# A change to a kernel

A Trainium2 kernel in Tile for eight cores. Each change is traced through the code before it is run; then its result is given, and at the end why.

## The inputs

From the reference program:

~~~python
kernel_name = 'mk_adaln_d1_jaxref_r4_6be65d'
~~~

The reference program's inputs, by name, type and shape, before any split over the cores:

~~~text
L0_attn_x: bfloat16 [2, 2048, 256]
L0_attn_Wq: bfloat16 [256, 256]
L0_attn_Wk: bfloat16 [256, 256]
L0_attn_Wv: bfloat16 [256, 256]
L0_attn_Wo: bfloat16 [256, 256]
L0_ffn_w1s: bfloat16 [256, 1024]
L0_ffn_w2s: bfloat16 [256, 1024]
L0_ffn_w3s: bfloat16 [1024, 256]
L0_ffn_W1: bfloat16 [8, 256, 1024]
L0_ffn_W2: bfloat16 [8, 256, 1024]
L0_ffn_W3: bfloat16 [8, 1024, 256]
L0_ffn_Wg: bfloat16 [256, 8]
L0_c: bfloat16 [2, 256]
L0_wmod: bfloat16 [256, 1536]
~~~

## The kernel

This version passes the check below.

~~~python
import numpy as np
import concourse.bass as bass
from concourse import mybir
from concourse.libnrt import PhysicalAddress, get_dma_mask_from_physical, logical_to_physical_core_id
F32 = mybir.dt.float32
F32R = mybir.dt.float32r
BF = mybir.dt.bfloat16
I32 = mybir.dt.int32
AF = mybir.ActivationFunctionType
OP = mybir.AluOpType
AX = mybir.AxisListType
PSUM = bass.MemoryType.PSUM
C = 64
NE = 8
WB = 6
NWARM = 8
SHIFT = 43.0
CAP = SHIFT + 70.0
def input_shard_spec():
    return {"L0_c": ("core_a", None)}
def kernel(tc, ins, outs):
    nc = tc.nc
    V, A, G, T, SY = nc.vector, nc.scalar, nc.gpsimd, nc.tensor, nc.sync
    mm = T.matmul
    x_d = ins["L0_attn_x"][:, :, :].rearrange("b s d -> (b s) d")
    out_d = outs[0][:, :, :].rearrange("b s d -> (b s) d")
    pid = nc.partition_id()
    with (
        tc.tile_pool(name="const", bufs=1) as cp,
        tc.tile_pool(name="wts", bufs=1) as wp,
        tc.tile_pool(name="work", bufs=1) as kp,
        tc.tile_pool(name="ps", bufs=1, space=PSUM) as pp,
        tc.tile_pool(name="tmp", bufs=2) as at,
    ):
        def bank(i, shape, dtype=F32):
            return pp.tile(shape, dtype, name=f"b{i}", tag=f"b{i}", bufs=1)
        rot = {"m": 0, "s": 0}
        def mbank(shape, dtype=F32):
            rot["m"] += 1
            return bank(6 + rot["m"] % 2, shape, dtype)
        def sbank(shape, dtype=F32, n=4):
            rot["s"] += 1
            return bank((0, 1, 2, 3, 5)[rot["s"] % n], shape, dtype)
        ak_cm = tc.tile_pool(name="akeep", bufs=1)
        ak = ak_cm.__enter__()
        xt = kp.tile([128, 5, 256], BF, name="xt")
        halo = ((pid * 4 + 31) % 32) * 128
        cT = cp.tile([128, 2], BF, name="cT")
        wmod = ak.tile([128, 2, 1536], BF, name="wmod")
        wmod_d = ins["L0_wmod"][:, :].rearrange("(k p) d -> p k d", p=128)
        flag = cp.tile([128, 1], F32, name="flag")
        wg = cp.tile([128, 2, 8], BF, name="wg")
        wnat = {n: ak.tile([128, 2, 256], BF, name="nat" + n) for n in ("Wq", "Wk", "Wv", "Wo")}
        flag_t = nc.inline_tensor(np.repeat(np.array([[0.0], [1], [1], [1], [0], [1], [1], [1]], np.float32), 128, 1))
        def load_w(eng, n):
            eng.dma_start(wnat[n][:], ins["L0_attn_" + n][:, :].rearrange("(k p) d -> p k d", p=128))
        x_own = x_d[bass.ds(pid * 512, 512), :].rearrange("(n p) d -> p n d", p=128)
        A.dma_start(cT[:], ins["L0_c"][:, :].rearrange("o (k p) -> p (o k)", p=128))
        SY.dma_start(xt[:, 0, :], x_d[bass.ds(halo, 128), :])
        SY.dma_start(xt[:, 1, :], x_own[:, 0, :])
        A.dma_start(wmod[:, :, 0:512], wmod_d[:, :, 0:512])
        load_w(SY, "Wk")
        load_w(SY, "Wq")
        SY.dma_start(xt[:, 2:5, :], x_own[:, 1:4, :])
        load_w(SY, "Wv")
        SY.dma_start(flag[:], flag_t[bass.ds(pid, 1), :].rearrange("a p -> p a"))
        load_w(SY, "Wo")
        SY.dma_start(wmod[:, :, 512:1536], wmod_d[:, :, 512:1536])
        SY.dma_start(wg[:], ins["L0_ffn_Wg"][:, :].rearrange("(k p) e -> p k e", p=128))
        w1, w2, w3 = [], [], []
        def load_ffn(e, pool):
            w1.append(pool.tile([128, 2, 1024], BF, name=f"w1_{e}"))
            w2.append(pool.tile([128, 2, 1024], BF, name=f"w2_{e}"))
            w3.append(pool.tile([128, 8, 256], BF, name=f"w3_{e}"))
            if e == 0:
                a, b, c = ins["L0_ffn_w1s"][:, :], ins["L0_ffn_w2s"][:, :], ins["L0_ffn_w3s"][:, :]
            else:
                a, b, c = (ins["L0_ffn_" + n][e - 1, :, :] for n in ("W1", "W2", "W3"))
            SY.dma_start(w1[e][:], a.rearrange("(k p) n -> p k n", p=128))
            SY.dma_start(w2[e][:], b.rearrange("(k p) n -> p k n", p=128))
            SY.dma_start(w3[e][:], c.rearrange("(k p) n -> p k n", p=128))
        ET = mybir.EngineType
        manual = tc.manual_schedule(engines={ET.PE, ET.Activation, ET.DVE, ET.Pool})
        manual.__enter__()
        ones = cp.tile([128, 128], F32, name="ones")
        V.memset(ones[:], 1.0)
        warm = cp.tile([128, 1], F32, name="warm")
        A.activation(warm[:], ones[:, 0:1], AF.Exp)
        wsrc = cp.tile([128, 512], BF, name="wsrc")
        V.memset(wsrc[:], 0.0)
        identb = cp.tile([128, 128], BF, name="identb")
        G.affine_select(identb[:], ones[:], [[1, 128]], OP.is_equal, 0.0, base=0, channel_multiplier=-1)
        identf = cp.tile([128, 128], F32, name="identf")
        G.affine_select(identf[:], ones[:], [[1, 128]], OP.is_equal, 0.0, base=0, channel_multiplier=-1)
        pio = cp.tile([128, 2], I32, name="pio")
        G.iota(pio[:], [[0, 2]], base=0, channel_multiplier=1)
        V.tensor_scalar(pio[:], pio[:], 4, 1, OP.logical_shift_right, OP.bitwise_and)
        eo = cp.tile([128, 2], F32, name="eo")
        V.tensor_copy(eo[:, 1:2], pio[:, 1:2])
        V.tensor_scalar(eo[:, 0:1], pio[:, 0:1], -1.0, 1.0, OP.mult, OP.add)
        nhalf = cp.tile([128, 5], F32, name="nhalf")
        G.memset(nhalf[:], -0.5)
        maskU = cp.tile([128, 2, 128], mybir.dt.int8, name="maskU")
        G.affine_select(maskU[:], ones[:].unsqueeze(1).to_broadcast([128, 2, 128]), [[0, 2], [-1, 128]], OP.is_gt, 0.0, base=0, channel_multiplier=1)
        gbc = kp.tile([128, 2, 256], F32, name="gbc")
        x2 = kp.tile([128, 4, 256], F32, name="x2")
        h2n = kp.tile([128, 4, 256], BF, name="h2n")
        h2Th = kp.tile([128, 2, 512], BF, name="h2Th")
        oh = kp.tile([128, 4, 8], BF, name="oh")
        S = kp.tile([128, 4, NE * C], BF, name="S")
        outt = kp.tile([128, 4, 256], BF, name="outt")
        slot = kp.tile([128, 4], F32, name="slot")
        posv = kp.tile([128, 4], F32, name="posv")
        rc = kp.tile([128, 4, 16], F32, name="rc")
        acts = kp.tile([128, 2, 8, 256], BF, name="acts")
        V1 = ak.tile([128, 5, 16, 32], F32, name="V1")
        Dv = ak.tile([128, 4, 16, 32], F32, name="Dv")
        q_eo = ak.tile([128, 2, 4, 2, 128], F32, name="q_eo")
        kT = ak.tile([128, 2, 640], F32, name="kT")
        wps = bank(4, [128, 512])
        for _ in range(NWARM):
            mm(wps[:], wsrc[:, 0:128], wsrc[:], start=True, stop=True)
        Ub = cp.tile([128, 128], BF, name="Ub")
        G.affine_select(Ub[:], ones[:], [[1, 128]], OP.is_gt, 0.0, base=0, channel_multiplier=-1)
        onesb = cp.tile([128, 128], BF, name="onesb")
        G.memset(onesb[:], 1.0)
        iotap = cp.tile([128, NE // 2], F32, name="iotap")
        G.iota(iotap[:], [[128, NE // 2]], base=0, channel_multiplier=1, allow_small_or_imprecise_dtypes=True)
        iota8 = cp.tile([128, NE], F32, name="iota8")
        G.iota(iota8[:], [[1, NE]], base=0, channel_multiplier=0, allow_small_or_imprecise_dtypes=True)
        iotar = cp.tile([128, NE * C], F32, name="iotar")
        G.iota(iotar[:], [[1, NE * C]], base=0, channel_multiplier=0, allow_small_or_imprecise_dtypes=True)
        G.memset(Dv[:, 1:4, :, 16:32], 0.0)
        G.memset(V1[:, 1:5, :, 16:32], 1.0)
        def filler(n, i):
            wps = bank(i, [128, 512])
            for _ in range(n):
                mm(wps[:], wsrc[:, 0:128], wsrc[:], start=True, stop=True)
        st = ak.tile([128, 5, 6], F32, name="st")
        mv = ak.tile([128, 5, 2], F32, name="mv")
        rs = ak.tile([128, 5], F32, name="rs")
        xn = ak.tile([128, 5, 256], F32, name="xn")
        def stats(i):
            V.bn_stats(st[:, i, :], xt[:, i, :])
            V.bn_aggr(mv[:, i, :], st[:, i, :])
        def rstd(lo, hi):
            V.tensor_scalar(rs[:, lo:hi], mv[:, lo:hi, 1], 1e-5, None, OP.add)
            G.tensor_tensor(rs[:, lo:hi], rs[:, lo:hi], nhalf[:, lo:hi], OP.pow)
        def norm(lo, hi):
            for i in range(lo, hi):
                V.tensor_scalar(xn[:, i, :], xt[:, i, :], mv[:, i, 0:1], rs[:, i : i + 1], OP.subtract, OP.mult)
        cf = cp.tile([128, 2], F32, name="cf")
        ce = cp.tile([128, 2], F32, name="ce")
        sc = cp.tile([128, 2], F32, name="sc")
        s3 = cp.tile([128, 2, 3], BF, name="s3")
        sr = cp.tile([128, 2], F32, name="sr")
        V.tensor_scalar(cf[:], cT[:], -80.0, None, OP.max)
        A.activation(ce[:], cf[:], AF.Exp, scale=-1.0)
        V.tensor_scalar(ce[:], ce[:], 1.0, None, OP.add)
        V.reciprocal(ce[:], ce[:])
        V.bn_stats(st[:, 0, :], xt[:, 0, :])
        V.tensor_tensor(sc[:], cf[:], ce[:], OP.mult)
        V.bn_aggr(mv[:, 0, :], st[:, 0, :])
        V.tensor_copy(s3[:, :, 0], sc[:])
        V.bn_stats(st[:, 1, :], xt[:, 1, :])
        V.tensor_tensor(sr[:], sc[:], s3[:, :, 0], OP.subtract)
        V.bn_aggr(mv[:, 1, :], st[:, 1, :])
        V.tensor_copy(s3[:, :, 1], sr[:])
        rstd(0, 2)
        V.tensor_tensor(sr[:], sr[:], s3[:, :, 1], OP.subtract)
        V.tensor_copy(s3[:, :, 2], sr[:])
        mod12 = kp.tile([128, 12], F32, name="mod12")
        def mods(m0, m1, mps):
            for m in range(m0, m1):
                for fh in range(2):
                    for kh in range(2):
                        mm(mps[:, 2 * (m - m0) + fh, :], wmod[:, kh, m * 256 + fh * 128 : m * 256 + fh * 128 + 128], s3[:, kh, :], start=kh == 0, stop=kh == 1)
            V.tensor_reduce(mod12[:, 2 * m0 : 2 * m1], mps[:], AX.X, OP.add)
        SA, CA, SB, CB = ((lambda k, m=m: mod12[:, 2 * m + k : 2 * m + k + 1]) for m in (0, 1, 3, 4))
        WT = {}
        def wtrans(n, wps):
            nat = wnat[n]
            for kh in range(2):
                for o2 in range(2):
                    T.transpose(wps[:, kh, o2 * 128 : o2 * 128 + 128], nat[:, o2, kh * 128 : kh * 128 + 128], identb[:])
            WT[n] = kp.tile([128, 2, 256], BF, name="T" + n)
            A.copy(WT[n][:], wps[:])
        hl = {}
        def hT_mm(lo, hi, hps):
            for kh in range(2):
                for i in range(lo, hi):
                    T.transpose(hps[kh][:, (i - lo) * 128 : (i - lo) * 128 + 128], xn[:, i, kh * 128 : kh * 128 + 128], identf[:])
        def hT_ev(lo, hi, hps):
            n = (hi - lo) * 128
            hf = ak.tile([128, 2, n], F32, name="hf", tag="hf", bufs=2)
            hh = ak.tile([128, 2, n], BF, name="hh", tag="hh", bufs=2)
            hlo = ak.tile([128, 2, n], BF, name="hlo", tag="hlo", bufs=2)
            A.activation(hf[:, 0], hps[0], AF.Identity, bias=SA(0), scale=CA(0))
            V.tensor_scalar(hf[:, 1], hps[1], CA(1), SA(1), OP.mult, OP.add)
            G.tensor_copy(hh[:, 0], hf[:, 0])
            A.copy(hh[:, 1], hf[:, 1])
            V.tensor_tensor(hlo[:, 0], hf[:, 0], hh[:, 0], OP.subtract)
            V.tensor_tensor(hlo[:, 1], hf[:, 1], hh[:, 1], OP.subtract)
            hl[lo] = [(0, hh[:, 0]), (1, hh[:, 1]), (0, hlo[:, 0]), (1, hlo[:, 1])]
        def kq_mm(lo, hi, t, ps):
            for a, nm in enumerate(("Wk", "Wq")):
                for z, (kh, w) in enumerate(hl[lo]):
                    mm(ps[a], WT[nm][:, kh, t * 128 : t * 128 + 128], w, start=z == 0, stop=z == 3)
        def kq_ev(lo, hi, t, ps):
            c0 = max(lo, 1)
            psv = ps[1][:, (c0 - lo) * 128 :].rearrange("p (c q) -> p c q", q=128)
            V.tensor_scalar(q_eo[:, t, c0 - 1 : hi - 1, 1, :], psv, eo[:, 1:2], None, OP.mult)
            A.copy(kT[:, t, lo * 128 : hi * 128], ps[0])
            A.activation(q_eo[:, t, c0 - 1 : hi - 1, 0, :], psv, AF.Copy, scale=eo[:, 0:1])
        def v_mm(lo, hi, ps):
            for i in range(lo, hi):
                for z, (kh, w) in enumerate(hl[lo]):
                    mm(ps[:, i - lo, :], w[:, (i - lo) * 128 : (i - lo) * 128 + 128], WT["Wv"][:, kh, :], start=z == 0, stop=z == 3)
        def v_ev(lo, hi, ps, part=2):
            for i in range(lo, hi):
                if part == 1:
                    if i:
                        (V if i % 2 else G).tensor_tensor(Dv[:, i - 1, :, 0:16], V1[:, i, :, 0:16], V1[:, i - 1, :, 0:16], OP.subtract)
                    continue
                psv = ps[:, i - lo, :].rearrange("p (h d) -> p h d", d=16)
                if i == 0:
                    A.activation(V1[:, 0, :, 0:16], psv, AF.Copy, scale=flag[:, 0:1])
                else:
                    A.copy(V1[:, i, :, 0:16], psv)
                    if part == 2:
                        (V if i % 2 else G).tensor_tensor(Dv[:, i - 1, :, 0:16], V1[:, i, :, 0:16], V1[:, i - 1, :, 0:16], OP.subtract)
        OTs, P_, Sc, ch = {}, {}, {}, {}
        order = (0, 1, 2, 3, 4)
        def scores(g):
            c, t = divmod(g, 2)
            Sb = Sc[g] = [bank(order[(4 * g + j) % 5], [128, 2, 2, 128]) for j in range(4)]
            for w in range(2):
                for j in range(4):
                    r = slice(32 * j, 32 * j + 32)
                    mm(Sb[j][:, w], kT[r, t, (c + w) * 128 : (c + w) * 128 + 128], q_eo[r, t, c], start=True, stop=True)
        def soft(g, after=None, before_exp=None):
            Sb = Sc.pop(g)
            P_[g] = []
            PP = [[ak.tile([128, 2, 2, 128], F32, name=n, tag=n, bufs=4) for n in ("P", "PL")] for _ in range(2)]
            for j in range(4):
                b = Sb[j]
                V.copy_predicated(b[:, 1], maskU[:], b[:, 0])
                A.activation(PP[j // 2][0][:, j % 2], b[:, 1], AF.Relu, bias=CAP, scale=-0.25)
                if j == 1 and after:
                    after()
            if before_exp:
                before_exp()
            for P, PL in PP:
                A.activation(P[:], P[:], AF.Exp, bias=CAP - SHIFT, scale=-1.0)
                G.affine_select(PL[:], P[:], [[0, 2], [0, 2], [1, 128]], OP.is_ge, 0.0, base=0, channel_multiplier=-1)
                P_[g].append((P, PL))
        def pv(g):
            c, t = divmod(g, 2)
            if t == 0:
                OTs[c] = bank(5, [128, 4, 128])
            OT = OTs[c]
            for par in range(2):
                for z in range(2):
                    for j in range(4):
                        h = 8 * t + 2 * j + par
                        P = P_[g][j // 2][z]
                        mm(OT[32 * j : 32 * j + 32, 2 * t + par, :], (V1, Dv)[z][:, c, h, :], P[:, j % 2, par, :], start=z == 0, stop=z == 1, tile_position=(0, 32 * j), skip_group_check=True)
        def stA1(c):
            o32 = ch[c, "o32"] = at.tile([128, 4, 128], F32, name="o32", tag="o32", bufs=2)
            A.copy(o32[:], OTs[c][:])
        def stA2(c):
            oT = ch[c, "oT"] = mbank([128, 4, 4, 32])
            for u in range(4):
                T.transpose(oT[:, u], ch[c, "o32"][:, u, :], identf[:])
        def stA3(c):
            oT = ch[c, "oT"]
            V.tensor_scalar(rc[:, c, :].rearrange("p (u j) -> p u j", u=4), oT[:, :, :, 16], 1e-35, None, OP.max)
            V.reciprocal(rc[:, c, :], rc[:, c, :])
            on = ch[c, "on"] = at.tile([128, 16, 16], F32, name="on", tag="on", bufs=2)
            V.tensor_tensor(on[:], oT[:].rearrange("p u j d -> p (u j) d")[:, :, 0:16], rc[:, c, :].unsqueeze(2).to_broadcast([128, 16, 16]), OP.mult)
        def stA4(c):
            oTT = ch[c, "oTT"] = mbank([128, 2, 128])
            for k in range(2):
                T.transpose(oTT[:, k, :], ch[c, "on"][:].rearrange("p h d -> p (h d)")[:, k * 128 : k * 128 + 128], identf[:])
        def stB1(c):
            onh = at.tile([128, 2, 128], BF, name="onh", tag="onh", bufs=2)
            onl = at.tile([128, 2, 128], BF, name="onl", tag="onl", bufs=2)
            A.copy(onh[:], ch[c, "oTT"][:])
            V.tensor_tensor(onl[:], ch[c, "oTT"][:], onh[:], OP.subtract)
            ch[c, "ohl"] = (onh, onl)
        def stB2(c):
            xp = ch[c, "xp"] = mbank([128, 256])
            for z in range(4):
                mm(xp[:], ch[c, "ohl"][z // 2][:, z % 2, :], WT["Wo"][:, z % 2, :], start=z == 0, stop=z == 3)
        def stB3(c):
            xg = at.tile([128, 256], F32, name="xg", tag="xg", bufs=2)
            V.tensor_tensor(xg[:], ch[c, "xp"][:], gbc[:, 0, :], OP.mult)
            G.tensor_tensor(x2[:, c, :], xg[:], xt[:, c + 1, :], OP.add)
        def stB4(c):
            st2 = at.tile([128, 6], F32, name="st2", tag="st2", bufs=2)
            mv2 = ch[c, "mv2"] = at.tile([128, 2], F32, name="mv2", tag="mv2", bufs=2)
            r2 = ch[c, "r2"] = at.tile([128, 1], F32, name="r2", tag="r2", bufs=2)
            V.bn_stats(st2[:], x2[:, c, :])
            V.bn_aggr(mv2[:], st2[:])
            V.tensor_scalar(r2[:], mv2[:, 1:2], 1e-5, None, OP.add)
            G.tensor_tensor(r2[:], r2[:], nhalf[:, 0:1], OP.pow)
        def stC1(c):
            hn = ch[c, "hn"] = at.tile([128, 256], F32, name="hn", tag="hn", bufs=2)
            V.tensor_scalar(hn[:], x2[:, c, :], ch[c, "mv2"][:, 0:1], ch[c, "r2"][:, 0:1], OP.subtract, OP.mult)
            G.tensor_copy(h2n[:, c, :], hn[:])
        def stC2(c):
            tps = ch[c, "tps"] = mbank([128, 2, 128])
            for kh in range(2):
                T.transpose(tps[:, kh, :], ch[c, "hn"][:, kh * 128 : kh * 128 + 128], identf[:])
        def stC3(c):
            hnT = ch[c, "hnT"] = at.tile([128, 2, 128], F32, name="hnT", tag="hnT", bufs=2)
            tps = ch[c, "tps"]
            A.copy(hnT[:], tps[:])
            cs = slice(c * 128, c * 128 + 128)
            for kh in range(2):
                A.activation(h2Th[:, kh, cs], tps[:, kh, :], AF.Identity, bias=SB(kh), scale=CB(kh))
        def stC4(c):
            lg = ch[c, "lg"] = mbank([128, 8])
            for kh in range(2):
                mm(lg[:], ch[c, "hnT"][:, kh, :], wgc[:, kh, :], start=kh == 0, stop=kh == 1)
        def stC5(c):
            lgs = ch[c, "lgs"] = at.tile([128, 8], F32, name="lgs", tag="lgs", bufs=4)
            V.tensor_tensor(lgs[:], ch[c, "lg"][:], lgb[:], OP.add)
        def stD1(c):
            lgs = ch[c, "lgs"]
            mx = at.tile([128, 8], F32, name="mx", tag="mx", bufs=2)
            mi = at.tile([128, 8], mybir.dt.uint32, name="mi", tag="mi", bufs=2)
            V.max(mx[:], lgs[:])
            V.max_index(mi[:], mx[:], lgs[:])
            mf = ch[c, "mf"] = at.tile([128, 1], F32, name="mf", tag="mf", bufs=2)
            V.tensor_copy(mf[:], mi[:, 0:1])
            V.tensor_scalar(oh[:, c, :], iota8[:], mf[:, 0:1], None, OP.is_equal)
        def stD2(c):
            pos = ch[c, "pos"] = mbank([128, 8])
            for c2 in range(c - c % 2, c + 1):
                mm(pos[:], Ub[:] if c2 == c else onesb[:], oh[:, c2, :], start=c2 % 2 == 0, stop=c2 == c)
        def stD3(c):
            pj = at.tile([128, 8], F32, name="pj", tag="pj", bufs=2)
            V.scalar_tensor_tensor(pj[:], ch[c, "pos"][:], 0.0, oh[:, c, :], OP.add, OP.mult, accum_out=posv[:, c : c + 1])
            V.scalar_tensor_tensor(slot[:, c : c + 1], ch[c, "mf"][:], float(C), posv[:, c : c + 1], OP.mult, OP.add)
        def buildS(c):
            V.tensor_scalar(S[:, c, :], iotar[:], slot[:, c : c + 1], None, OP.is_equal)
        w3g = kp.tile([128, 8, 256], BF, name="w3g")
        def scale_w3(lo, hi):
            for i in range(lo, hi):
                G.tensor_tensor(w3g[:, i, :], w3[0][:, i, :], gbc[:, 1, :], OP.mult)
        def steps():
            stA1(1)
            scores(5)
            stB2(0)
            stA2(1)
            soft(5, lambda: stB3(0))
            stA3(1)
            stB4(0)
            pv(4)
            stA4(1)
            scores(6)
            stB1(1)
            stB2(1)
            soft(6, lambda: stB3(1))
            stC1(0)
            stB4(1)
            pv(5)
            stC2(0)
            stA1(2)
            stC3(0)
            scores(7)
            stA2(2)
            soft(7)
            stA3(2)
            pv(6)
            stC4(0)
            stC5(0)
            stC1(1)
            stA4(2)
            stB1(2)
            stC2(1)
            stD1(0)
            scale_w3(0, 4)
            stC3(1)
            pv(7)
            stD2(0)
            stB2(2)
            stC4(1)
            stD3(0)
            buildS(0)
            stB3(2)
            stC5(1)
            stD1(1)
        hpA = [bank(i, [128, 256])[:] for i in range(2)]
        stats(2)
        norm(0, 2)
        wop = ak.tile([128, 2, 256], BF, name="wop")
        for o2 in range(2):
            for k in range(2):
                ks = slice(k * 128, k * 128 + 128)
                G.tensor_copy(wop[:, o2, ks].rearrange("p (r j d) -> p r j d", r=2, j=4), wnat["Wo"][:, o2, ks].rearrange("p (j r d) -> p r j d", j=4, r=2))
        wnat["Wo"] = wop
        mods(0, 2, bank(5, [128, 4, 3]))
        V.tensor_scalar(mod12[:, 2:4], mod12[:, 2:4], 1.0, None, OP.add)
        wtrans("Wk", bank(6, [128, 2, 256], BF))
        wtrans("Wq", bank(7, [128, 2, 256], BF))
        hT_mm(0, 2, hpA)
        stats(3)
        hT_ev(0, 2, hpA)
        wtrans("Wv", bank(6, [128, 2, 256], BF))
        wtrans("Wo", bank(7, [128, 2, 256], BF))
        ps0 = [bank(4, [128, 256])[:], bank(5, [128, 256])[:]]
        kq_mm(0, 2, 0, ps0)
        stats(4)
        rstd(2, 5)
        V.tensor_scalar(V1[:, 0, :, 16:32], ones[:, 0:16].unsqueeze(1).to_broadcast([128, 16, 16]), flag[:, 0:1], None, OP.mult)
        kq_ev(0, 2, 0, ps0)
        ps1 = [bank(6, [128, 256])[:], bank(7, [128, 256])[:]]
        kq_mm(0, 2, 1, ps1)
        scores(0)
        kq_ev(0, 2, 1, ps1)
        norm(2, 4)
        V.tensor_scalar(Dv[:, 0, :, 16:32], V1[:, 0, :, 16:32], -1.0, 1.0, OP.mult, OP.add)
        soft(0)
        psv = bank(7, [128, 2, 256])
        v_mm(0, 2, psv)
        hp = bank(6, [128, 2, 256])
        hpB = [hp[:, k] for k in range(2)]
        hT_mm(2, 4, hpB)
        v_ev(0, 2, psv)
        hT_ev(2, 4, hpB)
        scores(1)
        soft(1)
        pv(0)
        psb0 = bank(6, [128, 2, 256])
        psb0 = [psb0[:, k] for k in range(2)]
        kq_mm(2, 4, 0, psb0)
        kq_ev(2, 4, 0, psb0)
        norm(4, 5)
        psb1 = bank(7, [128, 2, 256])
        psb1 = [psb1[:, k] for k in range(2)]
        kq_mm(2, 4, 1, psb1)
        kq_ev(2, 4, 1, psb1)
        pv(1)
        stA1(0)
        scores(2)
        hp = bank(6, [128, 2, 128])
        hpC = [hp[:, k] for k in range(2)]
        hT_mm(4, 5, hpC)
        psv = bank(7, [128, 2, 256])
        v_mm(2, 4, psv)
        soft(2)
        v_ev(2, 4, psv, 0)
        scores(3)
        def between():
            v_ev(2, 4, psv, 1)
            hT_ev(4, 5, hpC)
        soft(3, before_exp=between)
        pv(2)
        mods(2, 6, bank(7, [128, 8, 3]))
        V.tensor_scalar(mod12[:, 8:10], mod12[:, 8:10], 1.0, None, OP.add)
        gcol = cp.tile([128, 2, 2], F32, name="gcol")
        gneg = cp.tile([128, 2, 2], F32, name="gneg")
        graw = mod12[:].rearrange("p (m k) -> p m k", k=2)[:, 2:6:3, :]
        V.tensor_scalar(gneg[:], graw, -2.0, None, OP.mult)
        V.scalar_tensor_tensor(gneg[:], graw, 2.0, gneg[:], OP.mult, OP.max)
        V.tensor_scalar(gcol[:], graw, 0.0, 0.5, OP.is_ge, OP.subtract)
        V.scalar_tensor_tensor(gcol[:], gneg[:], 0.5, gcol[:], OP.max, OP.mult)
        wgf = cp.tile([128, 2, 8], F32, name="wgf")
        V.tensor_copy(wgf[:], wg[:])
        wgc = cp.tile([128, 2, 8], F32, name="wgc")
        lgb = cp.tile([128, 8], F32, name="lgb")
        for kh in range(2):
            V.tensor_scalar(wgc[:, kh, :], wg[:, kh, :], CB(kh), None, OP.mult)
        psc = bank(6, [128, 2, 2, 128])
        for t in range(2):
            kq_mm(4, 5, t, [psc[:, t, k] for k in range(2)])
        for t in range(2):
            kq_ev(4, 5, t, [psc[:, t, k] for k in range(2)])
        psv = bank(7, [128, 1, 256])
        v_mm(4, 5, psv)
        v_ev(4, 5, psv)
        scores(4)
        gps = bank(6, [128, 2, 2, 128])
        for m in range(2):
            for k in range(2):
                mm(gps[:, m, k, :], gcol[:, m, k : k + 1].to_broadcast([128, 128]), identf[:], start=True, stop=True)
        lgp = bank(7, [128, 8])
        for kh in range(2):
            mm(lgp[:], SB(kh).to_broadcast([128, 128]), wgf[:, kh, :], start=kh == 0, stop=kh == 1)
        soft(4)
        A.copy(gbc[:], gps[:].rearrange("p m k f -> p m (k f)"))
        V.tensor_copy(lgb[:], lgp[:])
        stA2(0)
        stA3(0)
        pv(3)
        stA4(0)
        stB1(0)
        for e in range(WB):
            load_ffn(e, wp)
        steps()
        manual.__exit__(None, None, None)
        manual = tc.manual_schedule(engines={ET.Pool})
        manual.__enter__()
        stA1(3)
        stD2(1)
        stB4(2)
        stD3(1)
        stA2(3)
        buildS(1)
        stA3(3)
        stC1(2)
        scale_w3(4, 8)
        stA4(3)
        stC2(2)
        stB1(3)
        stC3(2)
        stB2(3)
        stB3(3)
        stC4(2)
        stB4(3)
        stC5(2)
        stC1(3)
        stC2(3)
        stC3(3)
        stC4(3)
        stC5(3)
        def route_rest():
            for c in range(2, 4):
                for f in (stD1, stD2, stD3, buildS):
                    f(c)
        ak_cm.__exit__(None, None, None)
        with tc.tile_pool(name="ffn", bufs=1) as fk, tc.tile_pool(name="ffw", bufs=2) as fw, tc.tile_pool(name="exact", bufs=1) as sk:
            for e in range(WB, 9):
                load_ffn(e, fk)
            every = fk.tile([128, 2, 8, 512], BF, name="every")
            acc = {}
            def accs(h, c):
                if (h, c) not in acc:
                    if h == 0:
                        b = bank(4, [128, 2, 256])
                        acc[0, 0], acc[0, 1] = b[:, 0, :], b[:, 1, :]
                    else:
                        acc[1, c] = bank(5 - c, [128, 256])[:]
                return acc[h, c]
            xe, ST, acte = {}, {}, {}
            def geglu(g_ps, u_ps, dst):
                hg = fw.tile([128, 512], BF, name="hg", tag="hg", bufs=3)
                A.activation(hg[:], g_ps, AF.Gelu)
                V.tensor_tensor(dst, hg[:], u_ps, OP.mult)
            def shared(h):
                cs = slice(256 * h, 256 * h + 256)
                for i2 in range(4):
                    gp = sbank([128, 2, 256], n=4 + (h == 0))
                    up = sbank([128, 2, 256], n=4 + (h == 0))
                    for ps, w in ((gp, w1), (up, w2)):
                        for ii in range(2):
                            i = 2 * i2 + ii
                            for kh in range(2):
                                mm(ps[:, ii, :], w[0][:, kh, i * 128 : i * 128 + 128], h2Th[:, kh, cs], start=kh == 0, stop=kh == 1)
                    geglu(gp[:].rearrange("p a b -> p (a b)"), up[:].rearrange("p a b -> p (a b)"), acts[:, h, 2 * i2 : 2 * i2 + 2, :].rearrange("p a b -> p (a b)"))
            begun = set()
            def begins(h, c):
                b = (h, c if h else 0)
                first = b not in begun
                begun.add(b)
                return first
            def shared_down(h, cs=(0, 1)):
                for c in cs:
                    for i in range(8):
                        mm(accs(h, c), acts[:, h, i, c * 128 : c * 128 + 128], w3g[:, i, :], start=begins(h, c), stop=False, skip_group_check=True)
            def dispatch(h):
                x_ = xe[h] = fk.tile([128, 2, NE, C], BF, name=f"xe{h}")
                for kh in range(2):
                    gx = sbank([128, NE, C], n=4 + (h == 0))
                    for c in range(2):
                        mm(gx[:], h2n[:, 2 * h + c, kh * 128 : kh * 128 + 128], S[:, 2 * h + c, :], start=c == 0, stop=c == 1)
                    V.tensor_scalar(x_[:, kh], gx[:], CB(kh), SB(kh), OP.mult, OP.add)
            def onehotT(h):
                st_ = ST[h] = fk.tile([128, NE // 2, 256], BF, name=f"ST{h}")
                sbc = sbank([128, 256], n=4 + (h == 0))
                for c in range(2):
                    mm(sbc[:, c * 128 : c * 128 + 128], slot[:, 2 * h + c : 2 * h + c + 1].to_broadcast([128, 128]), identf[:], start=True, stop=True)
                sbs = fk.tile([128, 256], F32, name=f"sbs{h}")
                A.copy(sbs[:], sbc[:])
                for pr in range(NE // 2):
                    V.tensor_scalar(st_[:, pr, :], sbs[:], iotap[:, pr : pr + 1], None, OP.is_equal)
            def gate_up(h, e):
                act = acte[h, e] = fw.tile([128, 8, C], BF, name="act", tag="act", bufs=4)
                fl = "p a b -> p (a b)"
                if h == 1 and e == NE - 1:
                    for part in range(2):
                        gu = sbank([128, 8, C], n=4 + (h == 0))
                        for k, w in enumerate((w1, w2)):
                            for ii in range(4):
                                i = 4 * part + ii
                                for kh in range(2):
                                    mm(gu[:, 4 * k + ii, :], w[e + 1][:, kh, i * 128 : i * 128 + 128], xe[h][:, kh, e, :], start=kh == 0, stop=kh == 1)
                        hg = fw.tile([128, 256], BF, name="hgl", tag="hgl", bufs=2)
                        A.activation(hg[:], gu[:, 0:4].rearrange(fl), AF.Gelu)
                        V.tensor_tensor(act[:, 4 * part : 4 * part + 4].rearrange(fl), hg[:], gu[:, 4:8].rearrange(fl), OP.mult)
                    return
                gp = sbank([128, 8, C], n=4 + (h == 0))
                up = sbank([128, 8, C], n=4 + (h == 0))
                for ps, w in ((gp, w1), (up, w2)):
                    for i in range(8):
                        for kh in range(2):
                            mm(ps[:, i, :], w[e + 1][:, kh, i * 128 : i * 128 + 128], xe[h][:, kh, e, :], start=kh == 0, stop=kh == 1)
                fl = "p a b -> p (a b)"
                geglu(gp[:].rearrange(fl), up[:].rearrange(fl), act[:].rearrange(fl))
            def down(h, pr, late=False):
                yp = mbank([128, 256])
                for i in range(8):
                    for k in range(2):
                        e = 2 * pr + k
                        mm(yp[64 * k : 64 * k + 64, :], acte[h, e][:, i, :], w3[e + 1][:, i, :], start=i == 0, stop=i == 7, tile_position=(0, 64 * k), skip_group_check=True)
                y = fw.tile([128, 256], BF, name="y", tag="y", bufs=4)
                V.tensor_tensor(y[:], yp[:], gbc[:, 1, :], OP.mult)
                if late:
                    return y
                combine(h, pr, y)
            def combine(h, pr, y, cs=(0, 1)):
                for c in cs:
                    mm(accs(h, c), ST[h][:, pr, c * 128 : c * 128 + 128], y[:], start=begins(h, c), stop=pr == NE // 2 - 1, skip_group_check=True)
            def finish(h, lo, hi):
                for c in range(lo, hi):
                    V.tensor_tensor(outt[:, 2 * h + c, :], accs(h, c), x2[:, 2 * h + c, :], OP.add)
            outd = out_d.rearrange("(r c p) d -> p r c d", r=8, c=4)
            def exchange(h, cc, parts, groups):
                pieces = [(g, lo, hi) for lo, hi in parts for g in groups]
                first = 0 if h == 0 else 1
                for arm in tc.SwitchCoreId([mybir.EngineType.Pool], n=256):
                    r = arm.logical % 8
                    phys = [logical_to_physical_core_id(arm.logical - r + k, arm.node_id_4) for k in range(8)]
                    masks = [get_dma_mask_from_physical(p, phys[0]) for p in phys]
                    to = PhysicalAddress.from_phys(phys[0])
                    for n, ((r0, r1), lo, hi) in enumerate(pieces):
                        if r0 <= r < r1:
                            cc.remote_dma(
                                every[:, h, r, lo * 256 : hi * 256],
                                outt[:, 2 * h + lo : 2 * h + hi, :].rearrange("p c d -> p (c d)"),
                                remote_sem=cc.sems[first + n],
                                pid=to.pnc,
                                routing_id=to.rid,
                                dma_engine_mask=masks[r],
                            )
                    if r == 0:
                        if h == 0:
                            cc.wait_entry_barrier(synchronizes=[every[:]])
                        for n, ((r0, r1), lo, hi) in enumerate(pieces):
                            count = sum(bin(m).count("1") for m in masks[r0:r1])
                            cc.wait_inc(cc.sems[first + n], count, acquire=[every[:, h, r0:r1, lo * 256 : hi * 256]])
                for lo, hi in parts:
                    for c in range(lo, hi):
                        SY.dma_start(outd[:, 0, 2 * h + c, :], outt[:, 2 * h + c, :])
                for (r0, r1), lo, hi in pieces:
                    for c in range(lo, hi):
                        SY.dma_start(outd[:, r0:r1, 2 * h + c, :], every[:, h, r0:r1, c * 256 : (c + 1) * 256])
            shared(0)
            dispatch(0)
            onehotT(0)
            G.memset(every[:].bitcast(F32), 0.0)
            manual.__exit__(None, None, None)
            lim = cp.tile([128, 3], F32, name="lim")
            bad = cp.tile([128, 3], F32, name="bad")
            badb = cp.tile([128, 1], BF, name="badb")
            badi = cp.tile([1, 1], I32, name="badi")
            def check():
                V.tensor_reduce(lim[:, 0:1], rc[:].rearrange("p c h -> p (c h)"), AX.X, OP.max)
                V.tensor_reduce(lim[:, 1:2], rc[:].rearrange("p c h -> p (c h)"), AX.X, OP.min)
                V.tensor_reduce(lim[:, 2:3], posv[:], AX.X, OP.max)
                V.tensor_scalar(bad[:, 0:1], lim[:, 0:1], 1e31, None, OP.is_gt)
                V.scalar_tensor_tensor(bad[:, 1:2], lim[:, 1:2], 1e-30, bad[:, 0:1], OP.is_lt, OP.max)
                V.scalar_tensor_tensor(badb[:], lim[:, 2:3], C - 0.5, bad[:, 1:2], OP.is_gt, OP.max)
                bp = mbank([1, 1])
                mm(bp[:], badb[:], onesb[:, 0:1], start=True, stop=True)
                V.tensor_copy(badi[:], bp[:])
            def f32t(name, *shape):
                return sk.tile([128, *shape], F32, name=name)
            def exact():
                ds = bass.ds
                spare = acts[:].rearrange("p h i t -> p (h i t)").bitcast(F32)
                kS = spare[:, 0:1280].rearrange("p (t n) -> p t n", t=2)
                qS = [w[8][:].rearrange("p k n -> p (k n)").bitcast(F32)[:, 0:640] for w in (w1, w2)]
                vS = f32t("vS", 5, 16, 16)
                xs = f32t("xs", 256)
                spare3 = w3[8][:].rearrange("p i f -> p (i f)").bitcast(F32)
                hs, sm = (spare3[:, 256 * k : 256 * k + 256].rearrange("p (w n) -> p w n", w=2) for k in range(2))
                hb = sk.tile([128, 2, 2, 128], BF, name="hb")
                a6, a2, a1 = f32t("a6", 6), f32t("a2", 2), f32t("a1", 1)
                def layernorm():
                    V.bn_stats(a6[:], xs[:])
                    V.bn_aggr(a2[:], a6[:])
                    V.tensor_scalar(a1[:], a2[:, 1:2], 1e-5, None, OP.add)
                    G.tensor_tensor(a1[:], a1[:], nhalf[:, 0:1], OP.pow)
                    V.tensor_scalar(xs[:], xs[:], a2[:, 0:1], a1[:, 0:1], OP.subtract, OP.mult)
                def transposed(src, i):
                    ps = bank(i, [128, 2, 128])
                    for k in range(2):
                        T.transpose(ps[:, k, :], src[:, k * 128 : k * 128 + 128], identf[:])
                    return ps
                def split():
                    A.copy(hb[:, 0], hs)
                    V.tensor_tensor(hb[:, 1], hs, hb[:, 0], OP.subtract)
                with tc.For_i(0, 5) as i:
                    V.tensor_copy(xs[:].unsqueeze(1), xt[:, ds(i, 1), :])
                    layernorm()
                    ps = transposed(xs, 0)
                    for k in range(2):
                        A.activation(hs[:, k, :], ps[:, k, :], AF.Identity, bias=SA(k), scale=CA(k))
                    split()
                    for b, nm, dst in ((1, "Wk", [kS[:, t] for t in range(2)]), (2, "Wq", qS)):
                        ps = bank(b, [128, 2, 128])
                        for t in range(2):
                            for z in range(4):
                                mm(ps[:, t, :], WT[nm][:, z % 2, t * 128 : t * 128 + 128], hb[:, z // 2, z % 2, :], start=z == 0, stop=z == 3)
                            V.tensor_copy(dst[t][:, ds(i * 128, 128)], ps[:, t, :])
                    ps = bank(3, [128, 1, 16, 16])
                    for z in range(4):
                        mm(ps[:].rearrange("p o h d -> p (o h d)"), hb[:, z // 2, z % 2, :], WT["Wv"][:, z % 2, :], start=z == 0, stop=z == 3)
                    V.tensor_copy(vS[:, ds(i, 1), :, :], ps[:])
                hmi = sk.tile([128, 1], I32, name="hmi")
                G.iota(hmi[:], [[0, 1]], base=0, channel_multiplier=1)
                V.tensor_scalar(hmi[:], hmi[:], 4, None, OP.logical_shift_right)
                V.tensor_copy(a1[:], hmi[:])
                hm = f32t("hm", 2, 16)
                V.memset(hm[:], 0.0)
                for t in range(2):
                    V.tensor_scalar(hm[:, t, 8 * t : 8 * t + 8], iota8[:], a1[:, 0:1], None, OP.is_equal)
                band, bandc = (spare[:, 1280 + 256 * k : 1536 + 256 * k].rearrange("p (w n) -> p w n", w=2) for k in range(2))
                G.memset(band, 0.0)
                G.affine_select(band[:, 0], band[:, 0], [[1, 128]], OP.is_gt, -1e30, base=0, channel_multiplier=-1)
                G.affine_select(band[:, 1], band[:, 1], [[-1, 128]], OP.is_ge, -1e30, base=0, channel_multiplier=1)
                first = f32t("first", 4)
                V.memset(first[:], 0.0)
                V.tensor_scalar(first[:, 0:1], flag[:], 1.0, 1e30, OP.subtract, OP.mult)
                qm, pT, oP, ys, hg = spare3[:, 512:768].rearrange("p (t n) -> p t n", t=2), hs, xs, xs, hb[:].rearrange("p a b c -> p (a b c)")
                o = spare[:, 1792:2048].rearrange("p (h d) -> p h d", h=16)
                nm_, den = f32t("nm", 1), f32t("den", 1)
                ohS, l8 = f32t("ohS", 4, 1 + NE), f32t("l8", NE)
                m8 = f32t("m8", 8)
                i8 = sk.tile([128, 8], mybir.dt.uint32, name="i8")
                with tc.For_i(0, 4) as c:
                    V.tensor_copy(bandc[:, 1], band[:, 1])
                    V.tensor_tensor(bandc[:, 0], band[:, 0], first[:, ds(c, 1)].to_broadcast([128, 128]), OP.add)
                    with tc.For_i(0, 16) as h:
                        for t in range(2):
                            V.tensor_tensor(qm[:, t, :], qS[t][:, ds(c * 128 + 128, 128)], hm[:, t, ds(h, 1)].to_broadcast([128, 128]), OP.mult)
                        ps = bank(0, [128, 256])
                        for t in range(2):
                            mm(ps[:], qm[:, t, :], kS[:, t, ds(c * 128, 256)], start=t == 0, stop=t == 1)
                        sv = sm.rearrange("p a b -> p (a b)")
                        V.scalar_tensor_tensor(sv, ps[:], 0.25, bandc.rearrange("p a b -> p (a b)"), OP.mult, OP.add)
                        V.tensor_reduce(nm_[:], sv, AX.X, OP.max)
                        V.tensor_scalar(nm_[:], nm_[:], -1.0, None, OP.mult)
                        A.activation(sv, sv, AF.Exp, bias=nm_[:, 0:1], scale=1.0, accum_out=den[:])
                        tp = bank(1, [128, 2, 128])
                        for w in range(2):
                            T.transpose(tp[:, w, :], sm[:, w, :], identf[:])
                        V.tensor_copy(pT, tp[:])
                        op = bank(2, [128, 1, 16])
                        for w in range(2):
                            mm(op[:, 0, :], pT[:, w, :], vS[:, ds(c + w, 1), ds(h, 1), :].rearrange("p a b d -> p (a b d)"), start=w == 0, stop=w == 1)
                        V.reciprocal(den[:], den[:])
                        V.tensor_scalar(o[:, ds(h, 1), :], op[:], den[:, 0:1], None, OP.mult)
                    for t in range(2):
                        V.tensor_copy(
                            oP[:, t * 128 : t * 128 + 128].rearrange("p (r j d) -> p r j d", r=2, j=4),
                            o[:, 8 * t : 8 * t + 8, :].rearrange("p (j r) d -> p r j d", r=2),
                        )
                    ps = transposed(oP, 0)
                    V.tensor_copy(hs, ps[:])
                    split()
                    ps = bank(1, [128, 256])
                    for z in range(4):
                        mm(ps[:], hb[:, z // 2, z % 2, :], WT["Wo"][:, z % 2, :], start=z == 0, stop=z == 3)
                    V.tensor_tensor(xs[:], ps[:], gbc[:, 0, :], OP.mult)
                    V.tensor_tensor(xs[:].unsqueeze(1), xs[:].unsqueeze(1), xt[:, ds(c + 1, 1), :], OP.add)
                    V.tensor_copy(x2[:, ds(c, 1), :], xs[:].unsqueeze(1))
                    layernorm()
                    ps = transposed(xs, 2)
                    V.tensor_copy(hs, ps[:])
                    for k in range(2):
                        V.tensor_scalar(h2Th[:, k, ds(c * 128, 128)], hs[:, k, :], CB(k), SB(k), OP.mult, OP.add)
                    ps = bank(3, [128, NE])
                    for k in range(2):
                        mm(ps[:], hs[:, k, :], wgc[:, k, :], start=k == 0, stop=k == 1)
                    V.tensor_tensor(l8[:], ps[:], lgb[:], OP.add)
                    V.max(m8[:], l8[:])
                    V.max_index(i8[:], m8[:], l8[:])
                    V.tensor_copy(a1[:], i8[:, 0:1])
                    V.tensor_scalar(ohS[:, ds(c, 1), 1:9].rearrange("p a e -> p (a e)"), iota8[:], a1[:, 0:1], None, OP.is_equal)
                sw1, sw2, sw3 = w1[8], w2[8], w3[8]
                mine = f32t("mine", 4, 1)
                V.memset(ohS[:, :, 0:1], 1.0)
                SY.dma_start(sw1[:], ins["L0_ffn_w1s"][:, :].rearrange("(k p) n -> p k n", p=128))
                SY.dma_start(sw2[:], ins["L0_ffn_w2s"][:, :].rearrange("(k p) n -> p k n", p=128))
                SY.dma_start(sw3[:], ins["L0_ffn_w3s"][:, :].rearrange("(k p) n -> p k n", p=128))
                with tc.For_i(0, 1 + NE) as e:
                    with tc.If(e > 0):
                        x_ = nc.s_assert_within(e - 1, 0, NE - 1, skip_runtime_bounds_check_because="e is 1 to 8 here")
                        for t_, n in ((sw1, "W1"), (sw2, "W2"), (sw3, "W3")):
                            SY.dma_start(t_[:], ins["L0_ffn_" + n][ds(x_, 1), :, :].rearrange("o (k p) n -> p (o k) n", p=128))
                    V.tensor_copy(mine[:], ohS[:, :, ds(e, 1)])
                    with tc.For_i(0, 8) as i:
                        gp, up = bank(0, [128, 512]), bank(1, [128, 512])
                        for ps, w in ((gp, sw1), (up, sw2)):
                            for k in range(2):
                                mm(ps[:], w[:, k, ds(i * 128, 128)], h2Th[:, k, :], start=k == 0, stop=k == 1)
                        A.activation(hg, gp[:], AF.Gelu)
                        V.tensor_tensor(hg, hg, up[:], OP.mult)
                        for c in range(4):
                            yp = bank(2 + c % 2, [128, 256])
                            mm(yp[:], hg[:, c * 128 : c * 128 + 128], sw3[:, ds(i, 1), :].rearrange("p a f -> p (a f)"), start=True, stop=True)
                            V.scalar_tensor_tensor(ys[:], yp[:], mine[:, c, :], gbc[:, 1, :], OP.mult, OP.mult)
                            V.tensor_tensor(x2[:, c, :], x2[:, c, :], ys[:], OP.add)
                for c in range(2):
                    mm(accs(0, c), wsrc[:, 0:128], wsrc[:, 0:256], start=c == 0, stop=c == 1, skip_group_check=True)
                G.memset(ST[0][:], 0.0)
                G.memset(h2Th[:, :, 256:512], 0.0)
                V.memset(slot[:, 2:4], -1.0)
                V.memset(S[:, 2:4, :], 0.0)
            gate_up(0, 0)
            gate_up(0, 1)
            route_rest()
            check()
            shared_down(0)
            for e in range(2, 6):
                gate_up(0, e)
                if e % 2:
                    down(0, e // 2 - 1)
            tc.mark_branch_hint_location("exact", hint=0, engines={ET.PE, ET.Activation, ET.DVE, ET.Pool})
            gate_up(0, 6)
            gate_up(0, 7)
            rv = nc.values_load(badi[:], min_val=0, max_val=128, skip_runtime_bounds_check_because="a count of at most 128")
            with tc.If(rv > 0, label="exact"):
                exact()
            with tc.collective(replica_groups=[list(range(8))], shared_outs=[every[:]], sems=5) as cc:
                for h in range(2):
                    y_late = []
                    for e in range(0, NE if h else 0):
                        gate_up(h, e)
                        if h and e == 1:
                            shared_down(1, (1,))
                        if e > 1 and e % 2:
                            y_late.append(down(h, e // 2 - 1, late=e >= NE - 3))
                    if h == 0:
                        down(0, 2)
                    if h == 0:
                        shared(1)
                        dispatch(1)
                        onehotT(1)
                    y3 = down(h, NE // 2 - 1, late=True)
                    if h == 1:
                        y_late.append(y3)
                        for pr, c in ((1, 0), (2, 0), (1, 1), (3, 0), (2, 1), (3, 1)):
                            combine(1, pr, y_late[pr], (c,))
                    else:
                        combine(h, NE // 2 - 1, y3)
                    finish(h, 0, 1)
                    finish(h, 1, 2)
                    if h == 0:
                        shared_down(1, (0,))
                    exchange(h, cc, *((((0, 1), (1, 2)), ((1, 4), (4, 8))) if h else (((0, 2),), ((1, 8),))))
~~~

## The check

Each version is built for the chip and then run in the instruction-level simulator with its race detector on. The run must end, and the outputs must be finite and agree with the reference within bounds. A version can fail by a data race, a semaphore race, a deadlock, NaN or inf, wrong values, a read of memory that it has not written, or a refusal by the build. The simulator fills memory that was never written with NaN and refuses most reads of bytes that still belong to an earlier tile. Tile gives a tile its slot at its first write; tiles of one tag take their slots in the order in which the code first writes them, while other ready work may be reordered; a deadlock over slots is found when the kernel is built.

## Change 1, to the kernel above

~~~diff
--- before.py
+++ after.py
@@ -372,17 +372,18 @@
             scores(7)
             stA2(2)
             soft(7)
+            stC1(1)
             stA3(2)
             pv(6)
+            stC2(1)
             stC4(0)
+            stC3(1)
             stC5(0)
-            stC1(1)
             stA4(2)
             stB1(2)
-            stC2(1)
             stD1(0)
             scale_w3(0, 4)
-            stC3(1)
+            A.activation(warm[:], ones[:, 0:1], AF.Gelu)
             pv(7)
             stD2(0)
             stB2(2)
~~~

### Trace

1. Hunk lines in order, all in `steps()`:
 - `stC1(1)` moves to directly after `soft(7)`: DVE writes tag `hn`, Pool writes `h2n[:, 1]`; reads `x2[:, 1]`, `mv2`, `r2`.
 - `stC2(1)` moves to after `pv(6)`: PE, one `mbank` tile.
 - `stC3(1)` moves to between `stC4(0)` and `stC5(0)`: ACT reads that tile, writes `hnT` and `h2Th[:, :, 128:256]`.
 - The three old places are removed.
 - `A.activation(warm[:], ones[:, 0:1], AF.Gelu)` is added before `pv(7)`: [128, 1] F32, SBUF.

2. Does the moved `stC1(1)` read finished inputs? `x2[:, 1]` comes from `stB3(1)`, called inside `soft(6)`. `mv2` and `r2` of chunk 1 come from `stB4(1)`, which follows `stC1(0)` and precedes `scores(7)`. All writers stand earlier in code. `r2` is finished by Pool's `OP.pow`, queued ahead of the `affine_select` pair of `soft(7)`, so DVE waits only on earlier Pool work.

3. Slots of the `at` tags: `hn` has 2 buffers. Chunk 0 takes one, chunk 1 the other, and chunk 2 arrives only at `stC1(2)`, after `steps()`. `hn` of chunk 0 is last read by `stC2(0)`. `hnT` also has 2: chunk 0 is read by `stC4(0)`, chunk 1 by `stC4(1)`, chunk 2 comes later. `lgs`, `mv2` and `r2` keep their order of first writes.

4. `mbank` rotation decides the banks, 6 + count % 2. Before `steps()`: `stA2(0)` count 1, bank 7; `stA4(0)` count 2, bank 6. Inside: `stB2(0)` 3/7, `stA2(1)` 4/6, `stA4(1)` 5/7, `stB2(1)` 6/6, `stC2(0)` 7/7, `stA2(2)` 8/6. New order then: `stC2(1)` 9/7, `stC4(0)` 10/6, `stA4(2)` 11/7, `stD2(0)` 12/6, `stB2(2)` 13/7, `stC4(1)` 14/6. Three calls are permuted and the total is unchanged, so later parity stands.

5. Could a new bank owner wait on a reader that waits on it? Bank 7: `stC2(0)` is read by `stC3(0)`, before `scores(7)`; `stC2(1)` follows. Its readers are the ACT copy and two Identity activations of `stC3(1)`, placed before `stA4(2)`, the next owner. That owner is read by `stB1(2)` before `stB2(2)`. Bank 6: `stA2(2)` is read by `stA3(2)` on DVE, placed before `stC4(0)`. `lg` of chunk 0 is read by `stC5(0)`, ahead of `stD2(0)`.

6. One pair runs the other way: `stC4(1)` (count 14, bank 6) is written in code before `stD3(0)` reads `pos` (count 12, bank 6). PE must wait for DVE there. Does DVE ahead of `stD3(0)` need `stC4(1)`? It holds `stC5(0)`, the DVE half of `stB1(2)` and `stD1(0)`; none reads `lg` of chunk 1, whose reader `stC5(1)` comes after `stD3(0)`. There is no cycle, and this stretch is untouched.

7. Cross-engine order under the manual schedule: PE runs `pv(6)`, `stC2(1)`, `stC4(0)`, `stA4(2)`. `stC2(1)` needs `hn` from DVE, after the copies of `soft(7)`, which need `scores(7)`, earlier on PE. `stA4(2)` needs `on` from `stA3(2)` and bank 7 freed by `stC3(1)`, which needs only `stC2(1)` and ACT work through `soft(7)`. Every wait named here points backwards.

8. The values: `stC3(1)` uses `SB(kh)`, `CB(kh)` from `mod12`, set by `mods(2, 6, ...)` and the +1 well before. `h2Th[:, :, 128:256]` is read first by `shared(0)` and `h2n[:, 1]` by `dispatch(0)`, both later. `wgc` and `lgb` precede `stC4(0)`.

9. The added Gelu: `ones` is written by `V.memset`; `warm` lives in `cp`, still open, and its earlier writer is also ACT. Nothing reads `warm`. Gelu is already used in `geglu`. The following ACT work in the main path is Copy, Identity and Gelu; the Trainium skill's ScalarE page says cheap functions sit in every set and that loads are placed by the compiler. The `exact()` Exp therefore gets its own load.

10. Weighing: the riskiest new access is `stC2(1)` in bank 7 ahead of `stA4(2)`; it closes because `stC3(1)` stands before `stA4(2)` and needs nothing from it. No race, unwritten read or slot cycle is found, and arithmetic is unchanged. The forecast is a pass.

Verdict before the run: it passes the check (chance of passing: 95 in 100).

### Result

The version passed the check.

## Why change 1 passed

A near version deadlocked:

~~~text
concourse.bass_interp.DeadlockException: Deadlock detected!
Tile b7_946 (needed by I-947, InstMatmult from kernel.py::284) is waiting for a slot of tag 'b7' (without tag= or offset=, a tile's tag is its name) of pool 'ps' (bufs=1); all of that tag's slots are held by b7_938.
If the tiles on a line above must be live at the same time, raise bufs= for their tag or give some of them another tag.
Core 0, ins I-948, InstMatmult from kernel.py::284 deadlocked waiting for instruction I-947, InstMatmult from kernel.py::284 to start in instruction I-948
[cut]
~~~

From that version to this one:

~~~diff
--- before.py
+++ after.py
@@ -378,4 +378,5 @@
             stC2(1)
             stC4(0)
+            stC3(1)
             stC5(0)
             stA4(2)
@@ -383,5 +384,4 @@
             stD1(0)
             scale_w3(0, 4)
-            stC3(1)
             A.activation(warm[:], ones[:, 0:1], AF.Gelu)
             pv(7)
~~~

The fragile place is bank 7, tag `b7`, with bufs=1. Counting `mbank` calls, `stC2(1)` takes `b7` (9th) and the next `b7` owner is `stA4(2)` (11th). The slot is released only after the ACT reads in `stC3(1)`: `A.copy(hnT[:], tps[:])` and two Identity activations.

PE and ACT are both in `tc.manual_schedule(...)`, so each keeps code order; this is read from the code and fits the message. In this version `stC3(1)` stands before `stA4(2)` and needs only `stC2(1)`, so `b7` frees.

In the near version `stC3(1)` stood after `stB1(2)`. ACT then meets `A.copy(onh[:], ch[c, "oTT"][:])` first, which needs the transposes of `stA4(2)`. Those need `b7`, held until `stC3(1)`, which is queued behind that copy: a cycle of PE and ACT. The message says `b7_946` waits for the slot held by `b7_938`. Counted back from `scores(7)`, line 372 in the first diff, line 284 is the `T.transpose` of `stA4`, so `b7_946` is `oTT`, here of `stA4(2)`; the `b7` owner before it is `tps` of `stC2(1)`.

Moving `stC3(1)` up, the only differing line, removes it. In the earlier passing kernel, `stC2(1)` itself came after `stB1(2)`, so no such overlap existed. Deciding rule: a one-slot tag is released only after its holder's last access, here its last reader, as read from the code and fitting the message.

The trace in hindsight. The forecast was right, for the right cause. Step 5 decided it: it named the readers of `stC2(1)`'s bank 7 tile and saw that `stC3(1)` precedes `stA4(2)`; step 10 adds that it needs nothing from it. Recounting step 4 gives the same banks: 9/7, 10/6, 11/7, 12/6, 13/7, 14/6. The pass settles the backward pair of step 6, `stC4(1)` against `stD3(0)` on bank 6, and the added Gelu of step 9 in the simulator; the chip's table loads were not run. No step rested on left-out lines.

To carry over. When a PSUM producer is moved earlier in a manually ordered schedule with one-slot banks, recount the bank rotation and check that every reader of the tile stands, on its own engine, ahead of work that needs that bank's next owner.
